# A change to a kernel

A Trainium2 kernel in raw Bass. Each change is traced through the code before it is run; then its result is given, and at the end why.

## The inputs

The reference program's inputs, by name, type and shape:

~~~text
L0_attn_a_x: float32 [2, 1024, 128]
L0_attn_a_Wq: float32 [128, 128]
L0_attn_a_Wk: float32 [128, 128]
L0_attn_a_Wv: float32 [128, 128]
L0_attn_a_Wo: float32 [128, 128]
L0_attn_b_fwd_a_logit: float32 [128]
L0_attn_b_fwd_Wx: float32 [128, 128]
L0_attn_b_fwd_bx: float32 [128]
L0_attn_b_fwd_Wgx: float32 [128, 128]
L0_attn_b_fwd_bgx: float32 [128]
L0_attn_b_fwd_Wga: float32 [128, 128]
L0_attn_b_fwd_bga: float32 [128]
L0_attn_b_fwd_Wo: float32 [128, 128]
L0_attn_b_fwd_bo: float32 [128]
L0_attn_b_bwd_a_logit: float32 [128]
L0_attn_b_bwd_Wx: float32 [128, 128]
L0_attn_b_bwd_bx: float32 [128]
L0_attn_b_bwd_Wgx: float32 [128, 128]
L0_attn_b_bwd_bgx: float32 [128]
L0_attn_b_bwd_Wga: float32 [128, 128]
L0_attn_b_bwd_bga: float32 [128]
L0_attn_b_bwd_Wo: float32 [128, 128]
L0_attn_b_bwd_bo: float32 [128]
L0_attn_b_ld_W: float32 [128, 128]
L0_attn_b_ld_b: float32 [128]
L0_ffn_weight: float32 [128, 128]
L0_ffn_alpha: float32 [1]
L0_ffn_bias: float32 [128]
L1_attn_a_Wq: float32 [128, 128]
L1_attn_a_Wk: float32 [128, 128]
L1_attn_a_Wv: float32 [128, 128]
L1_attn_a_Wo: float32 [128, 128]
L1_attn_a_bo: float32 [128]
L1_attn_b_W_query: float32 [16, 128, 8]
L1_attn_b_W_key: float32 [16, 128, 8]
L1_attn_b_W_val: float32 [16, 128, 8]
L1_attn_b_W_out: float32 [16, 8, 128]
L1_ffn_Wg: float32 [128, 8]
L1_ffn_We: float32 [128, 128]
L1_ffn_be: float32 [128]
~~~

## The kernel

This version passes the check below. Parts that the changes do not touch are left out, as marked.

~~~python
from contextlib import ExitStack
import numpy as np
import concourse.bass as bass
from concourse import mybir
ALU = mybir.AluOpType
ACT = mybir.ActivationFunctionType
AX = mybir.AxisListType
F32 = mybir.dt.float32
BF16 = mybir.dt.bfloat16
F16 = mybir.dt.float16
P = 128
B, S = 2, 1024
N = B * S
NC = N // 512
NT = N // P
# ... lines 16 to 25 left out
E = 8
# ... lines 27 to 43 left out
B_NAMES = ["f_a", "f_bx", "f_bgx", "f_bga", "f_bo", "b_a", "b_bx", "b_bgx", "b_bga", "b_bo", "ld_b",
           "ffn_b", "bo", "be", "alpha"]
WI = {n: i for i, n in enumerate(W_NAMES)}
BI = {n: i for i, n in enumerate(B_NAMES)}
def build(nc, xT, weights, biases, wg, out, stages=8):
    with ExitStack() as ctx:
        def sb(name, shape, dt=F32):
            return ctx.enter_context(nc.sbuf_tensor(name, shape, dt))
        def sem(name):
            return ctx.enter_context(nc.semaphore(name))
# ... lines 54 to 61 left out
        bank = [ctx.enter_context(nc.psum_tensor(f"bank{i}", [P, 512], F32)) for i in range(2)]
        wide = ctx.enter_context(nc.psum_tensor("wide", [P, 6, 512], F32))
        def bk(i):
            return wide[:, i, :] if i < 6 else bank[i - 6][:, :]
        x = sb("x", [P, N])
        xcsq = sb("xcsq", [P, 2 * N])
        xc, sq = xcsq[:, 0:N], xcsq[:, N:2 * N]
        xp = sb("xp", [P, B, PADW])
        W = sb("W", [P, len(W_NAMES), P])
        bias = sb("bias", [P, len(B_NAMES)])
        wgs = sb("wgs", [P, E])
        ident = sb("ident", [P, P])
        identb = sb("identb", [P, P], BF16)
        ones = sb("ones", [P, P])
        meanw = sb("meanw", [P, P])
        tri = sb("tri", [P, P])
        epsc = sb("epsc", [P, 1])
        keep = sb("keep", [P, E, NT])
        rank = sb("rank", [P, NT, E])
        maskq = sb("maskq", [P, WT, P], BF16)
# ... lines 82 to 88 stand in the diff
        eas = sb("eas", [P, 4])
        big = sb("big", [P, 7 * N])
        V = sb("V", [P, B * WT, H, D + 1])
        aT = sq
# ... lines 93 to 103 left out
        partf = big[:, 4 * N:4 * N + 3072].bitcast(BF16).rearrange("p (n i c) -> p n i c", n=2, i=3)
        of = big[:, 6 * N:6 * N + 512].rearrange("p (n c) -> p n c", n=4)
        denf = big[0:4 * H, 6 * N + 512:6 * N + 1024].rearrange("p (n c) -> p n c", n=4)
# ... lines 107 to 112 stand in the diff
        nmf = sb("nmf", [P, 4, 4])
        nms = sb("nms", [P, 4, 32], BF16)
        nmt = sb("nmt", [P, 4, 32], BF16)
# ... lines 116 to 132 left out
        rb = big[:, 3 * N:7 * N].rearrange("p (n t) -> p n t", n=2)
        rc = xcsq
        mgb = big[:, 4 * N:5 * N]
        me = sb("me", [P, NT, E])
        mw = sb("mw", [P, NT, E])
        moh = sb("moh", [P, NT * E])
        mloc = sb("mloc", [P, NT, E])
        mt1 = sb("mt1", [P, E, NT])
        mt2 = sb("mt2", [P, E, NT])
        mst = sb("mst", [P, 6, NT])
        mgate = sb("mgate", [P, NT])
# ... lines 144 to 146 left out
        q0_const = sem("q0_const")
        tw = sem("tw")
        tw_sum = sem("tw_sum")
# ... lines 150 to 157 stand in the diff
        part2, part3, part_v = sem("part2"), sem("part3"), sem("part_v")
        partw_out = [sem(f"partw_out{i}") for i in range(2)]
        q0_max = sem("q0_max")
# ... lines 161 to 181 left out
        g0v = sem("g0v")
        g0a = sem("g0a")
        at_out, o_mm = sem("at_out"), sem("o_mm")
# ... lines 185 to 197 stand in the diff
        def xnt(t):
            b, o = t // KT, HALF + P * (t % KT)
            return xp[:, b, o:o + P]
# ... lines 201 to 221 left out
            b, h = u // H, u % H
            return b, h // 2, 64 * (h % 2), h
        def place(i):
# ... lines 225 to 231 stand in the diff
        R_GELU2 = R_OUT + NC
# ... lines 233 to 238 stand in the diff
            for c in range(NC):
                sp.dma_start(xch(x, c), xT[:, 512 * c:512 * c + 512]).then_inc(x_loaded, 16)
                sp.wait_ge(x_loaded, 16 * (c + 1))
            sp.dma_start(W[:, :, :], weights).then_inc(w_loaded, 16)
            sp.dma_start(bias[:, :], biases).then_inc(w_loaded, 16)
            sp.dma_start(wgs[:, :], wg).then_inc(w_loaded, 16)
# ... lines 245 to 252 left out
            def windowed_attention():
                def store(b, k):
                    sp.wait_ge(part3, 2 * len(WG) * b + len(WG) * (2 - k))
                    for j, i in enumerate(ROW_PARTS[k]):
# ... lines 257 to 280 left out
                def batch_in(b):
# ... lines 282 to 284 left out
                    sp.dma_start(aT[:, S * b:S * b + S], ow_dram[b, :, 0:D, 0:S]).then_inc(w_in, 16)
# ... lines 286 to 328 left out
            def full_attention(layer):
# ... lines 330 to 360 left out
                def block_in(blk, c):
                    at = 512 * blk + P * c
                    sp.dma_start(aT[:, at:at + P], o_dram[blk, :, c, 0:D, :]).then_inc(o_in[blk], 16)
# ... lines 364 to 386 left out
            for stage in range(nst):
                if stage in (0, 4, 6):
                    layer = {0: 0, 4: 1, 6: 2}[stage]
# ... lines 390 to 393 left out
            for c in range(NC):
                sp.wait_ge(x_new, NC * (nst - 1) + c + 1)
                sp.dma_start(out[:, 512 * c:512 * c + 512], xch(x, c)).then_inc(stored, 16)
            sp.wait_ge(stored, 16 * NC)
        @block.gpsimd
        def _(pool):
            n = [0]
            def step(ins):
                n[0] += 1
                ins.then_inc(c_steps, 1)
                pool.wait_ge(c_steps, n[0])
            def select(v, op, fill, base, pattern, cm):
# ... lines 406 to 411 stand in the diff
            select(ident[:, :], ALU.not_equal, 1.0, 0, [[-1, P]], 1)
            step(pool.memset(xp[:, :, 0:HALF], 0.0))
            step(pool.memset(xp[:, :, HALF + S:PADW], 0.0))
            pool.drain().then_inc(ln_const, 1)
            pool.memset(onesb[:, :], 1.0).then_inc(ones_rows, 1)
            step(pool.memset(V[:, :, :, D:D + 1], 1.0))
            step(pool.memset(hmask[:, :], 1.0))
            select(hmask[:, :], ALU.is_ge, 0.0, 0, [[-D, H]], 1)
            select(hmask[:, :], ALU.is_ge, 0.0, D - 1, [[D, H]], -1)
            step(pool.memset(hmaskT[:, :, :], 1.0))
            select(hmaskT[:, :, :], ALU.is_equal, 0.0, 0, [[-1, H], [0, D + 1]], 1)
            step(pool.memset(s0[:, :, :, :], 0.0))
            pool.drain().then_inc(q0_const, 1)
            step(pool.memset(nms[:, :, :], 0.0))
            step(pool.memset(identb[:, :], 0.0))
            select(identb[:, :], ALU.not_equal, 1.0, 0, [[-1, P]], 1)
            step(pool.memset(maskq[:, :, :], 0.0))
# ... lines 429 to 432 left out
            step(pool.memset(maskk[:, :, :], 0.0))
# ... lines 434 to 439 left out
            step(pool.memset(tri[:, :], 1.0))
            select(tri[:, :], ALU.is_ge, 0.0, 0, [[1, P]], -1)
            step(pool.memset(keep[:, :, :], 1.0))
            step(pool.memset(keep[:, :, 0:1], 0.0))
            for e in range(E):
                step(pool.memset(rank[:, :, e:e + 1], float(E - e)))
            step(pool.memset(sel[:, :, :], 1.0))
            select(sel[:, :, :], ALU.is_ge, 0.0, 0, [[P, 4], [1, P]], -D)
            select(sel[:, :, :], ALU.is_ge, 0.0, D - 1, [[-P, 4], [-1, P]], D)
            step(pool.memset(selw[:, :, :], 0.0))
# ... lines 450 to 452 left out
            def split_shift(s, nm, rows):
                n = nm.shape[1]
                first, second = nms[0:rows, s % 4, 0:n], nms[0:rows, s % 4, n:2 * n]
                if s >= 4:
                    pool.wait_ge(nm_turned, s - 3)
# ... lines 458 to 505 stand in the diff
                pe.wait_ge(win_ready, 3)
                free = []
                m = 0
                for n, (kind, b, mov, cols, at) in enumerate(chunks()):
# ... lines 510 to 516 left out
                    if kind == "v":
                        for t in range(at, at + cols // P):
                            ins = mm(bk(n % CBUF)[:, (t - at) * P:(t - at + 1) * P], xwin[:, t // WT, t % WT, :], wn)
                        free.append(("v", n - m + 1))
                    else:
                        ins = mm(bk(n % CBUF)[:, 0:cols], wn, mov)
# ... lines 523 to 525 left out
            def project_full(layer):
                done = []
                for n, (kind, c, m) in enumerate(halves(layer)):
# ... lines 529 to 534 left out
                    pe.wait_ge(xn_ready, NC * (2 * layer + 2) + c + 1)
# ... lines 536 to 560 left out
            def zero_values():
                pe.wait_ge(g0v, 4)
                for b in range(B):
                    for t in range(WT):
                        ins = mm(bk(7)[0:H, 160 * b:160 * b + H * (D + 1)], s0t[:, b, t, :],
# ... lines 566 to 568 left out
            def zero_column():
                pe.wait_ge(g0v, 14)
                for b in range(B):
                    ins = mm(bk(7)[:, 400 + b:401 + b], z0[:, b, :, :].rearrange("p h d -> p (h d)"),
                             ones[0:H, 0:1])
                ins.then_inc(g0, 1)
            def keep_busy(count, o):
                cols = maskk[:, :, :].rearrange("p t k -> p (t k)")[:, 0:512]
                for _ in range(count):
                    mm(o, identb[:, :], cols)
            def windowed_attention():
                pe.wait_ge(part3, QK_W)
# ... lines 581 to 586 stand in the diff
                    n = len(WG) * u + g
                    t, k = WG[g]
                    if g == 0 and u % H % 4 < 2:
# ... lines 590 to 592 left out
                    mm(bk(g)[0:QT, 0:k * P], identb[0:QT, 0:QT],
                       maskq[0:QT, t:t + k, :].rearrange("p t k -> p (t k)"))
                def maximum(u, g, y):
# ... lines 596 to 598 left out
                    ins = mm(bk(g)[0:QT, (y - t) * P:(y - t + 1) * P], qopw[r:r + KR, p, q0:q0 + QT],
# ... lines 600 to 602 left out
                def mask_scores(u, g):
# ... lines 604 to 611 left out
                    mm(bk(3 + g)[:, 0:k * QT], identb[:, :], maskk[:, t:t + k, :].rearrange("p t k -> p (t k)"))
# ... lines 613 to 727 left out
            def project_out_window():
                pe.wait_ge(wx_read, len(WG) * UNITS)
                pe.wait_ge(moe_const, 1)
                for c in range(NC):
                    pe.wait_ge(w_rden, c // 2 + 1)
                    if c == 3:
                        pe.wait_ge(ws_exp, len(WG) * UNITS)
                    for j in range(4):
                        ins = mm(bk(c)[:, j * P:j * P + P], selw[:, 4 * (c % 2) + j, :], denw[:, c // 2, :])
# ... lines 737 to 744 stand in the diff
                pe.wait_ge(sc_exp, KT * SLOTS * layer)
                pe.wait_ge(pv_evac, UNITS + SLOTS * layer)
                pe.wait_ge(moe_const, 1)
                def spread(c):
                    pe.wait_ge(o_rden, NC * (layer - 1) + c + 1)
                    for j in range(4):
                        ins = mm(bk(c)[:, j * P:j * P + P], sel[:, j, :], rdenf[:, c, :])
# ... lines 752 to 768 stand in the diff
                for d in range(2):
                    p = "fb"[d]
                    for c in range(NC):
# ... lines 772 to 775 left out
                        mm(bk(c), w(p + "_x"), rg[:, 0, 512 * c:512 * c + 512]).then_inc(r_pe, 1)
                    for c in range(NC):
# ... lines 778 to 781 left out
                        mm(bk(4 + 2 * (n % 2)), w(p + "_gx"), u).then_inc(r_pe, 1)
                        mm(bk(5 + 2 * (n % 2)), w(p + "_ga"), u).then_inc(r_pe, 1)
                        n += 1
                pe.wait_ge(r_dve, R_SCAN)
                for c in range(NC):
                    mm(bk(c), w("f_o"), rg[:, 1, 512 * c:512 * c + 512], stop=False)
                    mm(bk(c), w("b_o"), rg[:, 2, 512 * c:512 * c + 512], start=False).then_inc(r_pe, 1)
# ... lines 789 to 811 stand in the diff
                    ternary()
# ... lines 813 to 842 stand in the diff
                    act.copy(xwin[:, b, :, P - 1:P],
                             xp[:, b, HALF:HALF + 1].unsqueeze(1).broadcast_to((P, WT, 1))).then_inc(win_ready, 1)
                def second(m, r, o):
                    act.wait_ge(residue, m + 1)
                    fn(o, r, ACT.Copy).then_inc(part2, 1)
                before = None
                m = 0
                for n, (kind, b, _, cols, at) in enumerate(chunks()):
                    src = bk(n % CBUF)[:, 0:cols]
                    act.wait_ge(proj_mm, n + 1)
                    if kind == "v":
                        fn(V[:, at:at + cols // P, :, 0:D], src.rearrange("p (t h d) -> p t h d", h=H, d=D),
                           ACT.Copy).then_inc(part_v, 1)
                    else:
                        if b and at == 0:
                            act.wait_ge(partw_out[int(kind == "q")], 96)
                        if kind == "k":
                            o = partk[:, :, at:at + cols]
                            fn(kf[:, b * KW + at:b * KW + at + cols], src, ACT.Copy)
                        else:
                            o = partq[:, :, at:at + cols]
                            if at == 0:
                                fn(q0f[:, b:b + 1], src[:, 0:1], ACT.Copy)
                        fn(o[:, 0, :], src, ACT.Copy).then_inc(part1, 1)
# ... lines 867 to 872 left out
            def project_full(layer):
                def second(k, c, m):
                    act.wait_ge(fp_res, m + 1)
                    fn(partf[:, k, 1, 512 * (c % 2):512 * (c % 2) + 512], res[:, m % 3, :],
                       ACT.Copy).then_inc(fp_second, 1)
                before = None
                for n, (kind, c, m) in enumerate(halves(layer), 3 * NC * (layer - 1)):
                    act.wait_ge(fp_mm, n + 1)
                    src = bk(4 + n % CBUF)
                    if kind == "v":
                        fn(V[:, 4 * c:4 * c + 4, :, 0:D], src.rearrange("p (t h d) -> p t h d", h=H, d=D),
                           ACT.Copy).then_inc(fp_v, 1)
                    else:
# ... lines 886 to 888 left out
                        fn(partf[:, k, 0, 512 * (c % 2):512 * (c % 2) + 512], src, ACT.Copy).then_inc(fp_first, 1)
# ... lines 890 to 906 left out
            def windowed_attention():
# ... lines 908 to 917 left out
                def values_out(u):
# ... lines 919 to 921 left out
                    fn(ow[:, u % 4, :], bk(6 + u % 2)[:, 0:OW], ACT.Copy).then_inc(pv_evac, 1)
# ... lines 923 to 928 left out
            def full_attention(layer):
                s0 = UNITS + (layer - 1) * SLOTS
                n0 = (layer - 1) * SLOTS
                def weights(i, t):
# ... lines 933 to 936 left out
                    fn(ptf[:, n % PTS, :], bk(4 + n % 3), ACT.Exp, scale=SCALE).then_inc(sc_exp, 1)
                def values_out(i):
# ... lines 939 to 942 left out
                    fn(of[:, s % 4, :], bk(7)[:, 0:P], ACT.Copy).then_inc(pv_evac, 1)
# ... lines 944 to 949 left out
            def recurrent():
                def r(ins):
                    ins.then_inc(r_act, 1)
                for c in range(NC):
                    act.wait_ge(xn_ready, NC * 2 + c + 1)
                    r(fn(rg[:, 0, 512 * c:512 * c + 512], xn(c), ACT.Gelu_apprx_tanh))
                fn(eas[:, 0:1], bcol("f_a"), ACT.Sigmoid).then_inc(ea_ready, 1)
                fn(eas[:, 1:2], bcol("b_a"), ACT.Sigmoid).then_inc(ea_ready, 1)
                for d in range(2):
                    p = "fb"[d]
                    for c in range(NC):
                        act.wait_ge(r_pe, 3 * NC * d + c + 1)
                        r(fn(rg[:, 1 + d, 512 * c:512 * c + 512], bk(c), ACT.Identity, bias=bcol(p + "_bx")))
                    for c in range(NC):
                        k = 2 * ((NC * d + c) % 2)
                        act.wait_ge(r_pe, 3 * NC * d + NC + 2 * c + 2)
                        r(fn(rb[:, 0, 512 * (NC * d + c):512 * (NC * d + c) + 512], bk(4 + k), ACT.Sigmoid, bias=bcol(p + "_bgx")))
                        r(fn(rb[:, 1, 512 * (NC * d + c):512 * (NC * d + c) + 512], bk(5 + k), ACT.Sigmoid, bias=bcol(p + "_bga")))
                for d in range(2):
                    for c in range(NC):
                        at = 512 * (NC * d + c)
                        act.wait_ge(r_dve, 2 * (NC * d + c) + 1)
                        r(fn(rc[:, at:at + 512], rb[:, 1, at:at + 512], ACT.Square))
                        act.wait_ge(r_act, R_SQ + 2 * (NC * d + c) + 1)
                        r(fn(rc[:, at:at + 512], rc[:, at:at + 512], ACT.Sqrt, scale=-1.0, bias=ones[:, 0:1]))
                for c in range(NC):
                    act.wait_ge(r_pe, 6 * NC + c + 1)
                    act.wait_ge(r_dve, R_HB)
                    r(fn(rg[:, 0, 512 * c:512 * c + 512], bk(c), ACT.Identity, scale=0.5, bias=eas[:, 3:4]))
                for c in range(NC):
                    act.wait_ge(r_dve, R_HB + c + 1)
                    r(fn(rb[:, 0, 512 * c:512 * c + 512], rg[:, 0, 512 * c:512 * c + 512], ACT.Gelu_apprx_tanh))
            def moe(k):
# ... lines 983 to 993 stand in the diff
                    windowed_attention()
                if stage == 2:
                    recurrent()
                if stage == 4 or stage == 6:
                    project_full(stage // 2 - 1)
                    full_attention(stage // 2 - 1)
                if stage == 5 or stage == 7:
                    moe(stage // 2 - 2)
        @block.vector
        def _(dve):
            def tt(o, a, b, op):
                return nc.vector.tensor_tensor(o, a, b, op)
            def spread(y, column):
                return tt(diag[:, y, :, :], ident[:, :].unsqueeze(1).broadcast_to((P, 4, P)),
# ... lines 1008 to 1029 stand in the diff
                dve.wait_ge(tw_sum, 1)
                nc.vector.tensor_scalar(ts_[:, 1:2], bk(6)[:, 0:1], 1.0 / (P * P), 0.7,
                                        ALU.mult, ALU.mult).then_inc(tw, 1)
                dve.wait_ge(tw, 2)
                nc.vector.tensor_scalar(ts_[:, 2:3], ts_[:, 1:2], -1.0, None, ALU.mult).then_inc(tw, 1)
                dve.wait_ge(tw, 3)
                nc.vector.tensor_scalar(tg[:, 0, :], w("tern"), ts_[:, 1:2], bcol("alpha"), ALU.is_gt, ALU.mult)
                nc.vector.tensor_scalar(tg[:, 1, :], w("tern"), ts_[:, 2:3], bcol("alpha"), ALU.is_lt,
                                        ALU.mult).then_inc(tw, 1)
                dve.wait_ge(tw, 4)
                tt(tern[:, :], tg[:, 0, :], tg[:, 1, :], ALU.subtract).then_inc(tw, 1)
            def project_window():
                for b in range(B):
                    dve.wait_ge(xn_ready, NC)
# ... lines 1044 to 1046 left out
                def third(m, r, o):
                    dve.wait_ge(part2, m + 1)
                    tt(o[:, 2, :], r, o[:, 1, :], ALU.subtract).then_inc(part3, 1)
                before = None
                m = 0
                for n, (kind, b, _, cols, at) in enumerate(chunks()):
                    if kind != "v":
                        o, r = (partk if kind == "k" else partq)[:, :, at:at + cols], res[:, m % CBUF, 0:cols]
# ... lines 1055 to 1057 left out
                        tt(r, bk(n % CBUF)[:, 0:cols], o[:, 0, :], ALU.subtract).then_inc(residue, 1)
# ... lines 1059 to 1064 left out
            def project_full(layer):
                def third(k, c, m):
                    dve.wait_ge(fp_second, m + 1)
                    o = partf[:, k, :, 512 * (c % 2):512 * (c % 2) + 512]
                    tt(o[:, 2, :], res[:, m % 3, :], o[:, 1, :], ALU.subtract).then_inc(fp_third, 1)
                before = None
                for n, (kind, c, m) in enumerate(halves(layer), 3 * NC * (layer - 1)):
                    if kind != "v":
# ... lines 1073 to 1076 left out
                        tt(res[:, m % 3, :], bk(4 + n % CBUF), partf[:, k, 0, 512 * (c % 2):512 * (c % 2) + 512],
                           ALU.subtract).then_inc(fp_res, 1)
# ... lines 1079 to 1087 left out
            def zero_maximum(b):
# ... lines 1089 to 1095 left out
                nc.vector.tensor_reduce(s0s[:, b, 0:1], q0x[:, b, :], AX.X, ALU.max).then_inc(q0_max, 1)
                dve.wait_ge(q0_max, 2 + 2 * b)
                nc.vector.tensor_scalar(s0s[:, b, 1:2], s0s[:, b, 0:1], -SCALE, None, ALU.mult).then_inc(g0v, 1)
# ... lines 1099 to 1102 left out
            def zero_divide():
                dve.wait_ge(g0, 4)
                k = 4
                for b in range(B):
                    tt(o0[:, b, :, :], bk(7)[0:H, 160 * b:160 * b + H * (D + 1)].rearrange("p (h d) -> p h d", h=H),
                       hmaskT[:, :, :], ALU.mult).then_inc(g0v, 1)
                    dve.wait_ge(g0v, k + 1)
                    nc.vector.tensor_reduce(o0s[:, b, :], o0[:, b, :, :].rearrange("p h d -> p d h"), AX.X,
                                            ALU.add).then_inc(g0v, 1)
                    dve.wait_ge(g0v, k + 2)
                    nc.vector.reciprocal(s0s[:, b, 2:3], o0s[:, b, D:D + 1]).then_inc(g0v, 1)
                    dve.wait_ge(g0v, k + 3)
                    nc.vector.tensor_scalar(o0s[:, b, 0:D], o0s[:, b, 0:D], s0s[:, b, 2:3], None,
                                            ALU.mult).then_inc(g0v, 1)
                    dve.wait_ge(g0v, k + 4)
                    tt(z0[:, b, :, :], hmaskT[:, :, 0:D], o0s[:, b, 0:D].unsqueeze(1).broadcast_to((H, H, D)),
                       ALU.mult).then_inc(g0v, 1)
# ... lines 1120 to 1128 left out
            def windowed_attention():
                def maximum(u, g):
                    t, k = WG[g]
                    dve.wait_ge(wx_ready, len(WG) * u + g + 1)
                    nc.vector.tensor_reduce(nmw[0:QT, u % 4, t:t + k],
                                            bk(g)[0:QT, 0:k * P].rearrange("p (t k) -> p t k", k=P),
                                            AX.X, ALU.max, negate=True).then_inc(wx_read, 1)
                def reciprocal(b):
                    dve.wait_ge(w_den, 16 * (b + 1))
                    nc.vector.reciprocal(denw[:, b, :], denw[:, b, :]).then_inc(w_rden, 1)
# ... lines 1139 to 1175 left out
            def reciprocal(layer, blk):
                dve.wait_ge(o_den, 16 * (NC * (layer - 1) + blk + 1))
                d = denf[:, blk, :]
                if layer == 1:
                    nc.vector.tensor_scalar(d, d, DEN_EPS, None, ALU.add).then_inc(o_eps, 1)
                    dve.wait_ge(o_eps, blk + 1)
                nc.vector.reciprocal(rdenf[:, blk, :], d).then_inc(o_rden, 1)
            def add_projection(layer, stage):
                for c in range(NC):
# ... lines 1185 to 1189 left out
                    tt(xch(aT, c), xch(aT, c), bk(c), ALU.mult).then_inc(at_out, 1)
# ... lines 1191 to 1194 left out
                for c in range(NC):
                    dve.wait_ge(o_mm, NC * layer + c + 1)
                    if layer == 1:
                        nc.vector.scalar_tensor_tensor(xch(x, c), bk(4 + c), bcol("bo"), xch(x, c), ALU.add,
                                                       ALU.add).then_inc(x_new, 1)
                    else:
                        tt(xch(x, c), bk(4 + c), xch(x, c), ALU.add).then_inc(x_new, 1)
            def ffn(k):
                for c in range(NC):
                    dve.wait_ge(f_mm, NC * k + c + 1)
                    nc.vector.scalar_tensor_tensor(xch(x, c), bk(4 + c), bcol("ffn_b"), xch(x, c), ALU.add,
                                                   ALU.add).then_inc(x_new, 1)
            def recurrent():
# ... lines 1208 to 1220 left out
                for d in range(2):
                    for c in range(NC):
# ... lines 1223 to 1226 left out
                        r(tt(g, g, rc[:, at:at + 512], ALU.mult))
                for d in range(2):
                    for b in range(B):
                        at = N * d + S * b
                        dve.wait_ge(r_dve, 2 * 2 * NC + 2 * NC)
                        a, g, h = rb[:, 1, at:at + S], rb[:, 0, at:at + S], rg[:, 1 + d, S * b:S * b + S]
                        if d:
                            a, g, h = a[:, ::-1], g[:, ::-1], h[:, ::-1]
                        r(nc.vector.tensor_tensor_scan(h, a, g, 0.0, ALU.mult, ALU.add))
                assert n[0] == R_SCAN, n[0]
                r(tt(eas[:, 2:3], bcol("f_bo"), bcol("b_bo"), ALU.add))
                dve.wait_ge(r_dve, n[0])
                r(nc.vector.tensor_scalar(eas[:, 3:4], eas[:, 2:3], 0.5, None, ALU.mult))
                assert n[0] == R_HB
                for c in range(NC):
                    dve.wait_ge(r_act, R_OUT + c + 1)
                    y = rg[:, 0, 512 * c:512 * c + 512]
                    r(tt(y, y, xn(c), ALU.add))
                for c in range(NC):
                    dve.wait_ge(r_pe, 7 * NC + c + 1)
                    y = rb[:, 1, 512 * c:512 * c + 512]
                    r(nc.vector.scalar_tensor_tensor(y, bk(4 + c), bcol("ld_b"), xn(c), ALU.add, ALU.add))
                    dve.wait_ge(r_dve, n[0])
                    tt(xch(x, c), y, xch(x, c), ALU.add).then_inc(x_new, 1)
            def moe(k):
                n = [0]
                def m(ins):
# ... lines 1254 to 1266 stand in the diff
                m(tt(me[:, :, :], me[:, :, :], wide8(mst[:, 2, :]), ALU.mult))
                m(nc.vector.tensor_reduce(mst[:, 3, :], me[:, :, :], AX.X, ALU.max))
                m(tt(mw[:, :, :], me[:, :, :], wide8(mst[:, 3, :]), ALU.is_equal))
                m(tt(mw[:, :, :], mw[:, :, :], rank[:, :, :], ALU.mult))
# ... lines 1271 to 1283 stand in the diff
                m(tt(mgate[:, :], mst[:, 5, :], mst[:, 3, :], ALU.mult))
                for c in range(NC):
                    if c >= 2:
# ... lines 1287 to 1297 stand in the diff
            for stage in range(nst):
                layernorm(stage)
                if stage == 0:
# ... lines 1301 to 1306 stand in the diff
                if stage in (1, 3):
                    ffn(stage // 2)
                if stage == 2:
                    recurrent()
                if stage == 4 or stage == 6:
                    full = stage // 2 - 1
                    project_full(full)
                    full_attention(full)
                    add_projection(full, stage)
                if stage == 5 or stage == 7:
                    moe(stage // 2 - 2)
def kernel(**inputs):
# ... lines 1319 to 1325 left out
    ws = {"wq0": a["L0_attn_a_Wq"].T, "wk0": a["L0_attn_a_Wk"].T, "wv0": a["L0_attn_a_Wv"].T,
          "wo0": a["L0_attn_a_Wo"].T, "ld": a["L0_attn_b_ld_W"], "tern": a["L0_ffn_weight"].T,
          "wq1": a["L1_attn_a_Wq"].T, "wk1": a["L1_attn_a_Wk"].T, "wv1": a["L1_attn_a_Wv"].T,
          "wo1": a["L1_attn_a_Wo"].T, "wq2": rows("L1_attn_b_W_query"), "wk2": rows("L1_attn_b_W_key"),
          "wv2": rows("L1_attn_b_W_val"), "wo2": a["L1_attn_b_W_out"].reshape(P, P), "we": a["L1_ffn_We"], **rec}
    bs = {f"{p}_{n}": a[f"L0_attn_b_{q}_{m}"] for p, q in (("f", "fwd"), ("b", "bwd"))
          for n, m in (("a", "a_logit"), ("bx", "bx"), ("bgx", "bgx"), ("bga", "bga"), ("bo", "bo"))}
    bs.update(ld_b=a["L0_attn_b_ld_b"], ffn_b=a["L0_ffn_bias"], bo=a["L1_attn_a_bo"], be=a["L1_ffn_be"],
# ... lines 1334 to 1346 left out
~~~

## The check

Each version is built for the chip and then run in the instruction-level simulator with its race detector on. The run must end, and the outputs must be finite and agree with the reference within bounds. A version can fail by a data race, a semaphore race, a deadlock, NaN or inf, wrong values, a read of memory that it has not written, or a refusal by the build. The simulator fills memory that was never written with NaN and refuses most reads of bytes that still belong to an earlier tile.

## Change 1, to the kernel above

~~~diff
--- before.py
+++ after.py
@@ -82,7 +82,12 @@
         maskk = sb("maskk", [P, WT, QT], BF16)
         hmask = sb("hmask", [P, H])
         hmaskT = sb("hmaskT", [H, H, D + 1])
-        ln_s = sb("ln_s", [P, 2, NT])
+        rowsel = sb("rowsel", [P, P])
+        mrow = sb("mrow", [P, 512])
+        mtmp = sb("mtmp", [P, 512])
+        wmean = sb("wmean", [P, 5])
+        wsum = sb("wsum", [P, 5])
+        bmean = sb("bmean", [P, 1])
         tern = sb("tern", [P, P])
         tg = sb("tg", [P, 2, P])
         ts_ = sb("ts_", [P, 4])
@@ -107,6 +112,7 @@
         rdenf = big[0:4 * H, 6 * N + 1024:6 * N + 1536].rearrange("p (n c) -> p n c", n=4)
         res = sb("res", [P, 3, 512])
         diag = res[:, 0:2, :].rearrange("p n (t c) -> p n t c", c=P)
+        ln_std_s, ln_rstd_s = xc[:, 0:512], xc[:, 512:1024]
         KQs = sb("KQs", [P, PAIRS * B * QW], BF16)
         qopw = KQs[:, :].rearrange("p (n c) -> p n c", n=PAIRS)
         qop = KQs[:, 0:PAIRS * N].rearrange("p (n c) -> p n c", n=PAIRS)
@@ -150,8 +156,11 @@
         ea_ready = sem("ea_ready")
         x_new = sem("x_new")
         ln_mean, ln_cent, ln_sq, ln_var = sem("ln_mean"), sem("ln_cent"), sem("ln_sq"), sem("ln_var")
-        ln_std, ln_rstd, ln_diag = sem("ln_std"), sem("ln_rstd"), sem("ln_diag")
+        ln_std, ln_rstd = sem("ln_std"), sem("ln_rstd")
         ln_b, xn_ready = sem("ln_b"), sem("xn_ready")
+        w_sum, w_scaled, w_centred = sem("w_sum"), sem("w_scaled"), sem("w_centred")
+        b_mean, b_centred, b_sum = sem("b_mean"), sem("b_centred"), sem("b_sum")
+        mt_mm, mt_evac, mt_add, mt_spread = sem("mt_mm"), sem("mt_evac"), sem("mt_add"), sem("mt_spread")
         win_ready = sem("win_ready")
         proj_mm = sem("proj_mm")
         part1, residue = sem("part1"), sem("residue")
@@ -185,13 +194,15 @@
         f_mm = sem("f_mm")
         r_pe, r_act, r_dve, r_pool = sem("r_pe"), sem("r_act"), sem("r_dve"), sem("r_pool")
         m_pe, m_act, m_dve, m_y = sem("m_pe"), sem("m_act"), sem("m_dve"), sem("m_y")
-        stored = sem("stored")
+        x_out, stored = sem("x_out"), sem("stored")
         def w(name):
             return W[:, WI[name], :]
         def bcol(name):
             return bias[:, BI[name]:BI[name] + 1]
         def xch(t, c):
             return t[:, 512 * c:512 * c + 512]
+        def quarters(t):
+            return t.rearrange("p (g q) -> p g q", g=4)
         def xn(c):
             b, o = c // 2, HALF + 512 * (c % 2)
             return xp[:, b, o:o + 512]
@@ -225,7 +236,9 @@
             blk, h = i // H, i % H
             return blk // 2, blk % 2, h // 2, 64 * (h % 2), h
         nst = min(stages, 8)
-        LN_MEAN, LN_STD = (0, 1, 0, 1), (2, 0, 2, 1)
+        MEANS = {0: 0, 6: 1}
+        TRACK, MEAN = 0, (7, 1)
+        CENTRED = ("wo0", "ld", "wo1", "wo2")
         R_U, R_G = [NC, 4 * NC], [2 * NC, 5 * NC]
         R_SQ = 7 * NC
         R_OUT = R_SQ + 4 * NC
@@ -233,6 +246,7 @@
         R_SCAN = 6 * NC + 2 * B
         R_HB = R_SCAN + 2
         M_PE, M_ACT, M_DVE = 3 + 2 * NC, 1 + NC, 17 + NC
+        WE, GATE = (5, 7, 2, 3), (0, 1, 4, 6)
         block = ctx.enter_context(nc.Block())
         @block.sync
         def _(sp):
@@ -406,6 +420,9 @@
                 step(pool.affine_select(out=v, in_=v, compare_op=op, fill=fill, base=base, pattern=pattern,
                                         channel_multiplier=cm))
             step(pool.memset(meanw[:, :], 1.0 / P))
+            step(pool.memset(rowsel[:, :], 0.0))
+            for g in range(4):
+                step(pool.memset(rowsel[32 * g:32 * g + 1, :], 1.0))
             step(pool.memset(epsc[:, :], LN_EPS))
             step(pool.memset(ones[:, :], 1.0))
             step(pool.memset(ident[:, :], 0.0))
@@ -458,48 +475,87 @@
                 pool.tensor_copy(first, nm).then_inc(nm_first, 1)
                 pool.wait_ge(nm_first, s + 1)
                 pool.tensor_tensor(second, nm, first, ALU.subtract).then_inc(nm_split, 1)
+            def add_means(t):
+                pool.wait_ge(mt_evac, t + 1)
+                pool.tensor_tensor(mrow[:, :], mrow[:, :], mtmp[:, :], ALU.add).then_inc(mt_add, 1)
             if nst > 0:
                 for u in range(UNITS):
                     pool.wait_ge(wx_read, len(WG) * (u + 1))
                     split_shift(u, nmw[0:QT, u % 4, :], QT)
+            for t in range(1, min(nst, 4)):
+                add_means(t)
             for layer in (1, 2):
                 if nst > 2 * layer + 2:
+                    add_means(2 * layer + 2)
                     for i in range(SLOTS):
                         n = (layer - 1) * SLOTS + i
                         pool.wait_ge(mx_read, 4 * (n + 1))
                         split_shift(UNITS + n, nmf[:, n % 4, :], P)
+                    if nst > 2 * layer + 3:
+                        add_means(2 * layer + 3)
         @block.tensor
         def _(pe):
             def mm(o, l, r, start=True, stop=True, **kw):
                 return nc.tensor.matmul(o, l, r, start=start, stop=stop, **kw)
-            def layernorm(k):
+            def track(c, i, chunk):
+                for g in range(4):
+                    ins = mm(bk(TRACK)[32 * g:32 * g + 32, P * c:P * c + P], wmean[:, i:i + 1].broadcast_to((P, 32)),
+                             chunk[:, P * g:P * g + P])
+                if c == NC - 1:
+                    ins.then_inc(mt_mm, 1)
+            def layernorm(k, tracked, after=None):
                 def mean(c):
                     if k == 0:
                         pe.wait_ge(x_loaded, 16 * (c + 1))
                     else:
                         pe.wait_ge(x_new, NC * (k - 1) + c + 1)
                     if c >= 2:
-                        pe.wait_ge(ln_cent, NC * k + c - 1)
-                    mm(bk(LN_MEAN[c]), meanw[:, :], xch(x, c)).then_inc(ln_mean, 1)
+                        pe.wait_ge(ln_cent, NC * MEANS[k] + c - 1)
+                    for g in range(4):
+                        ins = mm(bk(TRACK)[32 * g:32 * g + 32, P * c:P * c + P], meanw[:, 0:32],
+                                 xch(x, c)[:, P * g:P * g + P])
+                    if c == NC - 1:
+                        ins.then_inc(mt_mm, 1)
+                    mm(bk(MEAN[c % 2]), meanw[:, :], xch(x, c)).then_inc(ln_mean, 1)
                 def variance(c):
                     pe.wait_ge(ln_sq, NC * k + c + 1)
-                    if c:
-                        pe.wait_ge(ln_std, NC * k + c)
-                    for t in range(4 * c, 4 * c + 4):
-                        ins = mm(bk(3)[:, t:t + 1], sq[:, P * t:P * t + P], meanw[:, 0:1])
+                    if c >= 2:
+                        pe.wait_ge(ln_std, NC * k + c - 1)
+                    for g in range(4):
+                        ins = mm(bk(4 + c % 2)[32 * g:32 * g + 32, 0:P], meanw[:, 0:32], xch(sq, c)[:, P * g:P * g + P])
                     ins.then_inc(ln_var, 1)
                 def spread(c):
-                    pe.wait_ge(ln_diag, NC * k + c + 1)
-                    if c == 2:
-                        pe.wait_ge(xn_ready, NC * k + 1)
-                    mm(bk(LN_STD[c]), ones[:, :], res[:, c % 2, :]).then_inc(ln_b, 1)
+                    pe.wait_ge(ln_rstd, NC * k + c + 1)
+                    if c == 0:
+                        pe.wait_ge(mt_evac, tracked + 1)
+                    else:
+                        pe.wait_ge(xn_ready, NC * k + c)
+                    for g in range(4):
+                        ins = mm(bk(g)[:, P * c:P * c + P], rowsel[32 * g:32 * g + 32, :],
+                                 ln_rstd_s[32 * g:32 * g + 32, P * c:P * c + P])
+                    ins.then_inc(ln_b, 1)
                 if k == 6:
                     pe.wait_ge(m_act, M_ACT)
-                for step, c in ((mean, 0), (mean, 1), (variance, 0), (mean, 2), (variance, 1), (spread, 0),
-                                (mean, 3), (variance, 2), (spread, 1), (variance, 3), (spread, 2), (spread, 3)):
-                    step(c)
+                if k in MEANS:
+                    for step, c in ((mean, 0), (mean, 1), (variance, 0), (mean, 2), (variance, 1), (mean, 3)):
+                        step(c)
+                else:
+                    variance(0)
+                    variance(1)
+                spread(0)
+                variance(2)
+                spread(1)
+                variance(3)
+                spread(2)
+                if after:
+                    after(0)
+                spread(3)
+                if after:
+                    for c in range(1, NC):
+                        after(c)
             def ternary():
                 pe.wait_ge(tw, 1)
+                mm(bk(6)[:, 8:11], meanw[:, :], bias[:, BI["ld_b"]:BI["ld_b"] + 3]).then_inc(b_mean, 1)
                 mm(bk(6)[:, 0:1], ones[:, :], ts_[:, 0:1]).then_inc(tw_sum, 1)
             def project_window():
                 pe.wait_ge(xn_ready, NC)
@@ -581,6 +637,7 @@
                 pe.wait_ge(part_v, CHUNKS_W - QK_W)
                 pe.wait_ge(win_const, 1)
                 pe.wait_ge(tw, 2)
+                pe.wait_ge(b_sum, 1)
                 keep_busy(2, bk(6))
                 keep_busy(20, bk(7))
                 def mask_maximum(u, g):
@@ -737,8 +794,10 @@
                     ins.then_inc(rb_mm, 1)
                 pe.wait_ge(pv_evac, UNITS)
                 pe.wait_ge(g0v, 16)
+                pe.wait_ge(w_centred, 5)
                 for c in range(NC):
                     pe.wait_ge(at_out, c + 1)
+                    track(c, 0, xch(aT, c))
                     mm(bk(4 + c), w("wo0"), xch(aT, c)).then_inc(o_mm, 1)
             def project_out(layer):
                 pe.wait_ge(mx_read, 4 * SLOTS * layer)
@@ -752,17 +811,21 @@
                     ins.then_inc(rb_mm, 1)
                 def project(c):
                     pe.wait_ge(at_out, NC * layer + c + 1)
+                    track(c, 1 + layer, xch(aT, c))
                     mm(bk(4 + c), w("wo%d" % layer), xch(aT, c)).then_inc(o_mm, 1)
                 for c in range(NC):
                     spread(c)
                     if c:
                         project(c - 1)
                 project(NC - 1)
-            def ffn(k):
-                pe.wait_ge(tw, 5)
-                for c in range(NC):
-                    pe.wait_ge(xn_ready, NC * (1 + 2 * k) + c + 1)
-                    mm(bk(4 + c), tern[:, :], xn(c)).then_inc(f_mm, 1)
+            def ffn(k, c):
+                if c == 0:
+                    pe.wait_ge(tw, 5)
+                pe.wait_ge(xn_ready, NC * (1 + 2 * k) + c + 1)
+                mm(bk(4 + c), tern[:, :], xn(c)).then_inc(f_mm, 1)
+                if c == NC - 1:
+                    for j in range(NC):
+                        track(j, 4, xn(j))
             def recurrent():
                 pe.wait_ge(xn_ready, NC * 3)
                 n = 0
@@ -789,23 +852,43 @@
                 for c in range(NC):
                     pe.wait_ge(r_act, R_GELU2 + c + 1)
                     mm(bk(4 + c), w("ld"), rb[:, 0, 512 * c:512 * c + 512]).then_inc(r_pe, 1)
+                for c in range(NC):
+                    track(c, 1, rb[:, 0, 512 * c:512 * c + 512])
+            def logits(k, c):
+                pe.wait_ge(xn_ready, NC * (5 + 2 * k) + c + 1)
+                for t in range(4 * c, 4 * c + 4):
+                    ins = mm(bk(4)[:, t * E:(t + 1) * E], xnt(t), wgs[:, :])
+                if c == NC - 1:
+                    ins.then_inc(m_pe, 1)
             def moe(k):
-                pe.wait_ge(xn_ready, NC * (6 + 2 * k))
-                for t in range(NT):
-                    ins = mm(bk(0)[:, t * E:(t + 1) * E], xnt(t), wgs[:, :])
-                ins.then_inc(m_pe, 1)
-                for c in range(NC):
-                    mm(bk(4 + c), w("we"), xn(c)).then_inc(m_pe, 1)
+                def expert(c):
+                    mm(bk(WE[c]), w("we"), xn(c)).then_inc(m_pe, 1)
+                if k:
+                    pe.wait_ge(mt_add, 7)
+                    for c in range(NC):
+                        for g in range(4):
+                            ins = mm(bk(g)[:, P * c:P * c + P], rowsel[32 * g:32 * g + 32, :],
+                                     mrow[32 * g:32 * g + 32, P * c:P * c + P])
+                    ins.then_inc(mt_spread, 1)
+                expert(0)
+                expert(1)
                 pe.wait_ge(moe_const, 1)
                 pe.wait_ge(m_dve, M_DVE * k + 10)
-                mm(bk(1)[:, 0:P], tri[:, :], moh[:, :]).then_inc(m_pe, 1)
-                mm(bk(2)[:, 0:P], ones[:, :], moh[:, :]).then_inc(m_pe, 1)
+                mm(bk(6)[:, 0:P], tri[:, :], moh[:, :]).then_inc(m_pe, 1)
+                mm(bk(6)[:, P:2 * P], ones[:, :], moh[:, :]).then_inc(m_pe, 1)
+                if k:
+                    pe.wait_ge(x_out, NC)
+                expert(2)
+                expert(3)
                 for c in range(NC):
                     pe.wait_ge(m_dve, M_DVE * k + 17 + c + 1)
-                    mm(bk(c), ones[:, :], res[:, c % 2, :]).then_inc(m_pe, 1)
+                    if c == 0:
+                        pe.wait_ge(m_act, M_ACT * k + 2)
+                    mm(bk(GATE[c]), ones[:, :], res[:, c % 2, :]).then_inc(m_pe, 1)
             pe.wait_ge(ln_const, 1)
             for stage in range(nst):
-                layernorm(stage)
+                if stage in (0, 2):
+                    layernorm(stage, stage)
                 if stage == 0:
                     pe.wait_ge(w_loaded, 48)
                     project_window()
@@ -813,30 +896,52 @@
                     windowed_attention()
                     project_out_window()
                 if stage in (1, 3):
-                    ffn(stage // 2)
+                    layernorm(stage, stage, lambda c: ffn(stage // 2, c))
                 if stage == 2:
                     recurrent()
                 if stage == 4 or stage == 6:
+                    layernorm(stage, stage)
                     project_full(stage // 2 - 1)
                     full_attention(stage // 2 - 1)
                     project_out(stage // 2 - 1)
                 if stage == 5 or stage == 7:
+                    layernorm(stage, stage, lambda c: logits(stage // 2 - 2, c))
                     moe(stage // 2 - 2)
         @block.scalar
         def _(act):
             def fn(o, i, f, **kw):
                 return nc.scalar.activation(o, i, f, **kw)
-            def layernorm(k):
+            def layernorm(k, tracked):
+                def square(c):
+                    if k in MEANS:
+                        act.wait_ge(ln_cent, NC * MEANS[k] + c + 1)
+                    else:
+                        act.wait_ge(x_new, NC * (k - 1) + c + 1)
+                    fn(xch(sq, c), xch(x, c), ACT.Square).then_inc(ln_sq, 1)
                 def root(c):
                     act.wait_ge(ln_var, NC * k + c + 1)
-                    fn(ln_s[:, 0, 4 * c:4 * c + 4], bk(3)[:, 4 * c:4 * c + 4], ACT.Sqrt,
-                       bias=epsc[:, 0:1]).then_inc(ln_std, 1)
-                for c in range(NC):
-                    act.wait_ge(ln_cent, NC * k + c + 1)
-                    fn(xch(sq, c), xch(xc, c), ACT.Square).then_inc(ln_sq, 1)
-                    if c > 0:
-                        root(c - 1)
-                root(NC - 1)
+                    fn(ln_std_s[:, P * c:P * c + P], bk(4 + c % 2)[:, 0:P], ACT.Sqrt, bias=epsc[:, 0:1]).then_inc(ln_std, 1)
+                def keep_means():
+                    act.wait_ge(mt_mm, tracked + 1)
+                    if tracked >= 2:
+                        act.wait_ge(mt_add, tracked - 1)
+                    fn(mtmp[:, :] if tracked else mrow[:, :], bk(TRACK), ACT.Copy).then_inc(mt_evac, 1)
+                square(0)
+                square(1)
+                if k in MEANS:
+                    root(0)
+                    square(2)
+                    root(1)
+                    square(3)
+                    keep_means()
+                else:
+                    keep_means()
+                    root(0)
+                    square(2)
+                    root(1)
+                    square(3)
+                root(2)
+                root(3)
             def project_window():
                 act.wait_ge(xn_ready, NC)
                 for b in range(B):
@@ -983,11 +1088,11 @@
                 act.wait_ge(m_dve, M_DVE * k + 2)
                 fn(me[:, :, :], me[:, :, :], ACT.Exp).then_inc(m_act, 1)
                 for c in range(NC):
-                    act.wait_ge(m_pe, M_PE * k + 7 + c + 1)
-                    fn(xch(mgb, c), bk(c), ACT.Copy).then_inc(m_act, 1)
+                    act.wait_ge(m_pe, M_PE * k + (2 + c if c < 2 else 4 + c))
+                    fn(xch(mgb, c), bk(WE[c]), ACT.Identity, bias=bcol("be")).then_inc(m_act, 1)
             act.wait_ge(ln_const, 1)
             for stage in range(nst):
-                layernorm(stage)
+                layernorm(stage, stage)
                 if stage == 0:
                     project_window()
                     query_zero()
@@ -1008,22 +1113,40 @@
                           column.unsqueeze(2).broadcast_to((P, 4, P)), ALU.mult)
             def layernorm(k):
                 def centre(c):
-                    dve.wait_ge(ln_mean, NC * k + c + 1)
-                    tt(xch(xc, c), xch(x, c), bk(LN_MEAN[c]), ALU.subtract).then_inc(ln_cent, 1)
+                    dve.wait_ge(ln_mean, NC * MEANS[k] + c + 1)
+                    tt(xch(x, c), xch(x, c), bk(MEAN[c % 2]), ALU.subtract).then_inc(ln_cent, 1)
                 def rstd(c):
                     dve.wait_ge(ln_std, NC * k + c + 1)
-                    r = ln_s[:, 1, 4 * c:4 * c + 4]
-                    nc.vector.reciprocal(r, ln_s[:, 0, 4 * c:4 * c + 4]).then_inc(ln_rstd, 1)
-                    dve.wait_ge(ln_rstd, NC * k + c + 1)
-                    if c >= 2:
-                        dve.wait_ge(ln_b, NC * k + c - 1)
-                    spread(c % 2, r).then_inc(ln_diag, 1)
+                    nc.vector.reciprocal(ln_rstd_s[:, P * c:P * c + P], ln_std_s[:, P * c:P * c + P]).then_inc(ln_rstd, 1)
                 def normalise(c):
                     dve.wait_ge(ln_b, NC * k + c + 1)
-                    tt(xn(c), xch(xc, c), bk(LN_STD[c]), ALU.mult).then_inc(xn_ready, 1)
-                for step, c in ((centre, 0), (centre, 1), (centre, 2), (rstd, 0), (centre, 3), (rstd, 1),
-                                (normalise, 0), (rstd, 2), (normalise, 1), (rstd, 3), (normalise, 2), (normalise, 3)):
+                    tt(quarters(xn(c)), quarters(xch(x, c)), wide[:, 0:4, P * c:P * c + P], ALU.mult).then_inc(xn_ready, 1)
+                if k in MEANS:
+                    for c in range(NC):
+                        centre(c)
+                for step, c in ((rstd, 0), (rstd, 1), (normalise, 0), (rstd, 2), (normalise, 1), (rstd, 3),
+                                (normalise, 2), (normalise, 3)):
                     step(c)
+            def centre_weights():
+                for i, name in enumerate(CENTRED + ("tern",)):
+                    if name == "tern":
+                        dve.wait_ge(tw, 5)
+                    v = tern[:, :] if name == "tern" else w(name)
+                    nc.vector.tensor_reduce(wsum[:, i:i + 1], v, AX.X, ALU.add).then_inc(w_sum, 1)
+                dve.wait_ge(w_sum, 5)
+                nc.vector.tensor_scalar(wmean[:, :], wsum[:, :], 1.0 / P, None, ALU.mult).then_inc(w_scaled, 1)
+                dve.wait_ge(w_scaled, 1)
+                for i, name in enumerate(CENTRED + ("tern",)):
+                    v = tern[:, :] if name == "tern" else w(name)
+                    nc.vector.tensor_scalar(v, v, wmean[:, i:i + 1], None, ALU.subtract).then_inc(w_centred, 1)
+            def centre_biases():
+                dve.wait_ge(b_mean, 1)
+                m = bk(6)[:, 8:11]
+                nc.vector.tensor_reduce(bmean[:, :], m, AX.X, ALU.add)
+                b = bias[:, BI["ld_b"]:BI["ld_b"] + 3]
+                tt(b, b, m, ALU.subtract).then_inc(b_centred, 1)
+                dve.wait_ge(b_centred, 1)
+                tt(bmean[:, :], bmean[:, :], bk(6)[:, 9:10], ALU.add).then_inc(b_sum, 1)
             def ternary():
                 nc.vector.tensor_reduce(ts_[:, 0:1], w("tern"), AX.X, ALU.add,
                                         apply_absolute_value=True).then_inc(tw, 1)
@@ -1254,13 +1377,23 @@
                     n[0] += 1
                     ins.then_inc(m_dve, 1)
                     dve.wait_ge(m_dve, M_DVE * k + n[0])
-                logits = bk(0)[:, 0:NT * E].rearrange("p (t e) -> p t e", e=E)
+                logits = bk(4)[:, 0:NT * E].rearrange("p (t e) -> p t e", e=E)
+                def true_x(c):
+                    if c == 0:
+                        dve.wait_ge(mt_spread, 1)
+                        dve.wait_ge(b_sum, 1)
+                    v = quarters(xch(x, c))
+                    nc.vector.scalar_tensor_tensor(v, wide[:, 0:4, P * c:P * c + P], bmean[:, 0:1], v, ALU.add,
+                                                   ALU.add).then_inc(x_out, 1)
                 def wide8(t):
                     return t.unsqueeze(2).broadcast_to((P, NT, E))
                 dve.wait_ge(moe_const, 1)
                 dve.wait_ge(m_pe, M_PE * k + 1)
                 m(nc.vector.tensor_reduce(mst[:, 0, :], logits, AX.X, ALU.max))
                 m(tt(me[:, :, :], logits, wide8(mst[:, 0, :]), ALU.subtract))
+                if k:
+                    true_x(0)
+                    true_x(1)
                 dve.wait_ge(m_act, M_ACT * k + 1)
                 m(nc.vector.tensor_reduce(mst[:, 1, :], me[:, :, :], AX.X, ALU.add))
                 m(nc.vector.reciprocal(mst[:, 2, :], mst[:, 1, :]))
@@ -1271,13 +1404,16 @@
                 m(nc.vector.tensor_reduce(mst[:, 4, :], mw[:, :, :], AX.X, ALU.max))
                 onehot = moh[:, :].rearrange("p (t e) -> p t e", e=E)
                 m(tt(onehot, mw[:, :, :], wide8(mst[:, 4, :]), ALU.is_equal))
-                dve.wait_ge(m_pe, M_PE * k + 7)
-                m(nc.vector.tensor_copy(mt1[:, :, :], bk(2)[:, 0:P].rearrange("p (t e) -> p e t", e=E)))
+                if k:
+                    true_x(2)
+                    true_x(3)
+                dve.wait_ge(m_pe, M_PE * k + 5)
+                m(nc.vector.tensor_copy(mt1[:, :, :], bk(6)[:, P:2 * P].rearrange("p (t e) -> p e t", e=E)))
                 m(nc.vector.tensor_tensor_scan(mt2[:, :, :].rearrange("p e t -> p (e t)"),
                                                keep[:, :, :].rearrange("p e t -> p (e t)"),
                                                mt1[:, :, :].rearrange("p e t -> p (e t)"), 0.0, ALU.mult, ALU.add))
                 m(tt(mt2[:, :, :], mt2[:, :, :], mt1[:, :, :], ALU.subtract))
-                m(tt(mloc[:, :, :], bk(1)[:, 0:P].rearrange("p (t e) -> p t e", e=E),
+                m(tt(mloc[:, :, :], bk(6)[:, 0:P].rearrange("p (t e) -> p t e", e=E),
                      mt2[:, :, :].rearrange("p e t -> p t e"), ALU.add))
                 m(nc.vector.scalar_tensor_tensor(mloc[:, :, :], mloc[:, :, :], float(CAP), onehot, ALU.is_le, ALU.mult))
                 m(nc.vector.tensor_reduce(mst[:, 5, :], mloc[:, :, :], AX.X, ALU.add))
@@ -1287,11 +1423,13 @@
                         dve.wait_ge(m_pe, M_PE * k + 7 + c - 1)
                     m(spread(c % 2, mgate[:, 4 * c:4 * c + 4]))
                 assert n[0] == M_DVE, n[0]
+                if k:
+                    dve.wait_ge(x_out, NC)
                 for c in range(NC):
                     dve.wait_ge(m_act, M_ACT * k + 2 + c)
+                    dve.wait_ge(m_pe, M_PE * k + 7 + c + 1)
                     y = xch(xc, c)
-                    nc.vector.scalar_tensor_tensor(y, bk(4 + c), bcol("be"), xch(mgb, c), ALU.add,
-                                                   ALU.mult).then_inc(m_y, 1)
+                    tt(y, bk(GATE[c]), xch(mgb, c), ALU.mult).then_inc(m_y, 1)
                     dve.wait_ge(m_y, NC * k + c + 1)
                     tt(xch(x, c), y, xch(x, c), ALU.add).then_inc(x_new, 1)
             dve.wait_ge(ln_const, 1)
@@ -1301,6 +1439,8 @@
                     dve.wait_ge(w_loaded, 48)
                     project_window()
                     ternary()
+                    centre_biases()
+                    centre_weights()
                     zero_heads()
                     windowed_attention()
                     add_projection(0, 0)
~~~

### Trace

1. Diff in order.
 - Buffers: `ln_s` goes; `rowsel`, `mrow`, `mtmp`, `wmean`, `wsum`, `bmean` come; `ln_std_s`, `ln_rstd_s` alias xc[0:1024].
 - Semaphores: `ln_diag` goes; `w_*`, `b_*`, `mt_*`, `x_out` come.
 - Constants: MEANS, TRACK=0, MEAN=(7,1), WE=(5,7,2,3), GATE=(0,1,4,6).
 - Pool: `rowsel` memsets, `add_means`.
 - PE: `track` in bank 0, new `layernorm` (variance in banks 4/5, spread over 0-3), `b_mean` in bank 6, waits on `b_sum` and `w_centred`, ffn and logits as callbacks, moe banks moved.
 - ACT: squares read x, `root`, `keep_means`, moe copy with bias `be`.
 - DVE: x centred in place, `centre_weights`, `centre_biases`, `true_x`, moe banks.

2. Space. Added per partition: rowsel 512, mrow 2048, mtmp 2048, and wmean, wsum, bmean 44 bytes; ln_s returns 128. Net is about 4.5 KB. The full total needs left-out allocations, so it cannot be formed here.

3. Constants. Does anything read `rowsel` before it is written? `rowsel[32 * g:32 * g + 1, :]` gets 1.0 after a zero fill, each through `step`, all before the drain that increments `ln_const`. The PE, ACT and DVE stage loops wait on that first.

4. Layout of the tracked means. `track` writes partitions 32g..32g+31, columns 128c.. of bank 0 from `chunk[:, P * g:P * g + P]`, so row 32g, column 128c+j is token 512c+128g+j. `spread` multiplies `rowsel[32g:32g+32]` by the same rows into `bk(g)[:, P*c:...]`; DVE reads `wide[:, 0:4, P * c:P * c + P]` against `quarters(x)`, index (g,q) = token 128g+q. They agree. All 32 rows of a group hold finite copies, so a zero weight meets no NaN. Four start=True matmuls in one bank clear only written-bits and no group accumulates, so data survives. Start partitions 0/32/64/96 and 32-row tiles are tile positions the Trainium skill's TensorE page allows; its PSUM page warns that different row tiles must not share a bank concurrently, and here row group g always targets bank g.

5. Layernorm k=0. mean(0): bank 0 and bank 7; mean(1): bank 1; mean(2) waits `ln_cent`≥1, mean(3) ≥2, releasing banks 7 and 1. PE reaches variance(0) needing `ln_sq`≥1, which ACT gives after centre(0). ACT square(2) needs `ln_cent`≥3, hence mean(2), which PE issues after variance(0). keep_means waits `mt_mm`≥1 from mean(3), which precedes spread(0) on PE. spread(0) waits `ln_rstd`≥1, following all centres, and `mt_evac`≥1. Then variance(2) waits `ln_std`≥1, spread(1) `xn_ready`≥1, and so on. No cycle. Bank 0 cannot be overwritten before ACT has copied it. DVE writes x in place only after `ln_mean`, whose matmul follows the track matmuls on PE.

6. Other stages, `mt_mm` counts: stage 0 mean 1, wo0 2, ffn 3, recurrent 4, ffn 5, wo1 6, mean at k=6 7, wo2 8. keep_means at k waits k+1: all eight match. The stage-5 MoE has no track, but k=6 recentres x.

7. `add_means` and mtmp. Pool add(2) reads mrow left by add(1), with no direct wait. Is it ordered? It waits `mt_evac`≥3; ACT's third evacuation waits `mt_add`≥1. The last, add(7), waits `mt_evac`≥8, behind `mt_add`≥6. The same wait protects mtmp from overwrite. Pool order 1,2,3,4, slots,5,6, slots,7 follows the stages, so no hang. mrow is first written by ACT at tracked=0.

8. Callbacks. ffn(0) writes bank 4, where variance(2) lay. It runs after spread(2), which waited `ln_rstd`≥3 (relative), hence root(2) finished. Bank 5 follows spread(3), hence root(3). The last ffn tracks into bank 0 after `xn_ready` 4, so normalise has left it. logits use bank 4 in the same way. variance(0), variance(1) at k=1 overwrite banks 4, 5: their squares wait x_new 1 and 2, given after DVE read those banks.

9. Weights and biases. DVE sums five weights, waits `w_sum`≥5, scales, then subtracts, giving `w_centred`=5. PE waits 5 before using wo0; ld, wo1, wo2 and tern come later on PE. Columns ld_b, ffn_b, bo are indices 10-12. `bmean` is their sum plus ffn_b again (column 9), matching two ffn stages. The reduce into bmean has no increment; does the last add read it stale? An intervening DVE op carries `b_centred`, which is awaited, and DVE is strict FIFO; the Trainium skill says one intervening op or a wait removes that stale read. Bank 6 is next written by keep_busy after `b_sum`≥1.

10. Track reads. aT chunk c is tracked before the projection matmul, and ACT's next square into sq waits x_new after that `o_mm`. In recurrent, bank 0 is written after `r_act`≥R_GELU2+NC, so ACT has read it.

11. moe. m_pe: logits 1, experts 2,3, tri and ones 4,5, experts 6,7, gates 8-11. ACT waits 2,3,6,7; DVE waits 5 then 8+c; `m` steps reach 10 at onehot, 17 at mgate, 21 at the end. k=1: spreads go to banks 0-3 after `mt_add`≥7; true_x(0,1) and true_x(2,3) give `x_out` 4, and PE waits that before expert(2) in bank 2. PE issues tri and ones before that wait and DVE issues true_x(2,3) before waiting for 5, so no cycle. Gate banks 0,1 are free, bank 4 (logits) and bank 6 are read before m_dve 18. Each DVE op has at most one PSUM tensor.

12. Stage 6 start. mean(0) writes banks 0 and 7: `m_act`≥5 covers bank 7, x_new 21 covers gate bank 0; mean(1) waits x_new 22 for bank 1. variance(0) on bank 4 follows ln_cent, after all of DVE's moe. y in xc[0:512] is finished before root(0) overwrites it.

13. Weighing. No fault was met. The riskiest access is the reuse of bank 0 for tracked means and rstd spread; `pe.wait_ge(mt_evac, tracked + 1)` closes it. Remaining doubt is the unformed space total and build acceptance of row groups at partition 96. A pass is forecast.

Verdict before the run: it passes the check (chance of passing: 82 in 100).

### Result

The version passed the check. It also gave the right result on a Trainium2 chip.

## Why change 1 passed

A near version failed with a data race:

~~~text
PsumBankConflict: PSUM bank conflict (core 0): DVE READ(bank0) and the earlier PE WRITE(bank0) both use PSUM bank 0, partitions 0-31, and nothing orders them: the earlier instruction is PE instruction #5008 and engine DVE is only synchronized with PE instructions through #5003.
Prior Instruction I-9207 :  PE Matmult out=[dt.float32@bank0_set:[[512, 128], [1, 512]]] in=[dt.float32@x_set:[[2048, 128], [1, 512]], dt.float32@meanw_set:[[128, 128], [1, 128]]] start_tensor_calc=True stop_tensor_calc=True tile_size=(128, 128) tile_position=(0, 0)  update:S[ln_mean]++1
[cut]
~~~

From that version to this one:

~~~diff
--- before.py
+++ after.py
@@ -238,5 +238,5 @@
         nst = min(stages, 8)
         MEANS = {0: 0, 6: 1}
-        TRACK = 0
+        TRACK, MEAN = 0, (7, 1)
         CENTRED = ("wo0", "ld", "wo1", "wo2")
         R_U, R_G = [NC, 4 * NC], [2 * NC, 5 * NC]
@@ -517,5 +517,5 @@
                     if c == NC - 1:
                         ins.then_inc(mt_mm, 1)
-                    mm(bk(6 + c % 2), meanw[:, :], xch(x, c)).then_inc(ln_mean, 1)
+                    mm(bk(MEAN[c % 2]), meanw[:, :], xch(x, c)).then_inc(ln_mean, 1)
                 def variance(c):
                     pe.wait_ge(ln_sq, NC * k + c + 1)
@@ -1115,5 +1115,5 @@
                 def centre(c):
                     dve.wait_ge(ln_mean, NC * MEANS[k] + c + 1)
-                    tt(xch(x, c), xch(x, c), bk(6 + c % 2), ALU.subtract).then_inc(ln_cent, 1)
+                    tt(xch(x, c), xch(x, c), bk(MEAN[c % 2]), ALU.subtract).then_inc(ln_cent, 1)
                 def rstd(c):
                     dve.wait_ge(ln_std, NC * k + c + 1)
~~~

The tightest place is the start of stage 6. There `mean(0)` waits for `x_new` to reach 21, which covers only chunk 0 of the preceding `moe`. DVE may still have chunks 1 to 3 to multiply, reading `bk(GATE[c])` from banks 1, 4 and 6.

The line that keeps this right is `TRACK, MEAN = 0, (7, 1)`.
- Bank 0 held gate 0, which was read before `x_new` 21.
- Bank 7 held expert output. ACT's copies are covered by `pe.wait_ge(m_act, M_ACT)`.
- Bank 1 held gate 1, and `mean(1)` waits for `x_new` 22.

The near version used `bk(6 + c % 2)`, so `mean(0)` wrote bank 6, which is `GATE[3]`. The message's tensor `bank0` is `bk(6)`, not `bk(0)`. Its prior instruction reads `x_set` and `meanw_set` and raises `ln_mean`.

The numbers fit: gate 3 as #5003, four tracking matmuls, then the mean as #5008. The DVE read is therefore likely chunk 3's `tt(y, bk(GATE[c]), xch(mgb, c), ALU.mult)`; the message does not print it.

The deciding rule comes from the message: two engines' accesses to one PSUM bank and the same partitions must be ordered. The Trainium skill's PSUM page agrees. The near version on a chip: not run.

The trace in hindsight. The forecast was right. Step 12 decided it: "`m_act`≥5 covers bank 7, x_new 21 covers gate bank 0; mean(1) waits x_new 22 for bank 1". Recounted, 1 + NC is 5, and NC * 5 + c + 1 gives 21 and 22. 

Step 13 names the reuse of bank 0 as the riskiest access, while the near run broke on the bank of the means, which step 12 had already closed.

The result settles two open doubts: the space total, which rested on left-out allocations, and the build's acceptance of row groups at partition 96. The chip also gave the right result.

To carry over. When a change moves matmul outputs to other PSUM banks and the next stage starts on a per-chunk semaphore, check for each bank it writes first whether the count awaited covers that bank's last reader, including readers of later chunks.
